# A change to a kernel

A Trainium2 kernel in Tile for eight cores. Each change is traced through the code before it is run; then its result is given, and at the end why.

## The reference

~~~python
import numpy as np
import jax
import jax.numpy as jnp
def _softmax(x, axis=-1):
    return jax.nn.softmax(x, axis=axis)
def _gelu(x):
    return jax.nn.gelu(x, approximate=True)
def _silu(x):
    return jax.nn.silu(x)
def _sigmoid(x):
    return jax.nn.sigmoid(x)
def _layernorm(x, axis=-1, eps=1e-05):
    m = jnp.mean(x, axis=axis, keepdims=True)
    v = jnp.var(x, axis=axis, keepdims=True)
    return (x - m) / jnp.sqrt(v + eps)
def _scatter_add(tgt, idx, src, axis=0):
    return tgt.at[idx].add(src)
def _segment_sum(src, seg, n):
    return jax.ops.segment_sum(src, seg, n)
kernel_name = 'mk_adaln_d1_jaxref_r8_9bf67d'
def setup_float32(seed: int=0):
    np.random.seed(seed)
    _w = jnp.asarray
    def _L0_attn_setup():
        import jax, jax.numpy as jnp
        import numpy as np
        DMODEL = 256
        HEADS = 16
        DHEAD = DMODEL // HEADS
        key = jax.random.key(0)
        ks = jax.random.split(key, 9)
        s = 0.02
        x = jax.random.normal(ks[0], (4, 256, DMODEL), dtype=jnp.float32)
        Wq = jax.random.normal(ks[1], (DMODEL, DMODEL), dtype=jnp.float32) * s
        bq = jax.random.normal(ks[2], (DMODEL,), dtype=jnp.float32) * s
        Wk = jax.random.normal(ks[3], (DMODEL, DMODEL), dtype=jnp.float32) * s
        bk = jax.random.normal(ks[4], (DMODEL,), dtype=jnp.float32) * s
        Wv = jax.random.normal(ks[5], (DMODEL, DMODEL), dtype=jnp.float32) * s
        bv = jax.random.normal(ks[6], (DMODEL,), dtype=jnp.float32) * s
        Wo = jax.random.normal(ks[7], (DMODEL, DMODEL), dtype=jnp.float32) * s
        bo = jax.random.normal(ks[8], (DMODEL,), dtype=jnp.float32) * s
        return {'x': x, 'Wq': Wq, 'bq': bq, 'Wk': Wk, 'bk': bk, 'Wv': Wv, 'bv': bv, 'Wo': Wo, 'bo': bo}
    _L0_attn_in = _L0_attn_setup()
    def _L0_ffn_setup():
        import jax, jax.numpy as jnp
        import numpy as np
        NUM_EXPERTS = 8
        TOP_K = 2
        EMB = 256
        MLP = 512
        B, S = (4, 128)
        key = jax.random.key(0)
        ks = jax.random.split(key, 5)
        scale_x = 1.0
        return {'x': jax.random.normal(ks[0], (B, S, EMB), dtype=jnp.float32), 'gate_kernel': jax.random.normal(ks[1], (EMB, NUM_EXPERTS), dtype=jnp.float32) / np.sqrt(EMB), 'w0_kernel': jax.random.normal(ks[2], (NUM_EXPERTS, EMB, MLP), dtype=jnp.float32) / np.sqrt(EMB), 'w1_kernel': jax.random.normal(ks[3], (NUM_EXPERTS, EMB, MLP), dtype=jnp.float32) / np.sqrt(EMB), 'wo_kernel': jax.random.normal(ks[4], (NUM_EXPERTS, MLP, EMB), dtype=jnp.float32) / np.sqrt(MLP)}
    _L0_ffn_in = _L0_ffn_setup()
    _L0_c = _w((lambda *s: np.random.randn(*s).astype(np.float32) * 0.05)(4, 256))
    _L0_wmod = _w((lambda *s: np.random.randn(*s).astype(np.float32) * 0.05)(256, 6 * 256) * 256 ** (-0.5))
    _d = {'L0_attn_x': _L0_attn_in['x'], 'L0_attn_Wq': _L0_attn_in['Wq'], 'L0_attn_bq': _L0_attn_in['bq'], 'L0_attn_Wk': _L0_attn_in['Wk'], 'L0_attn_bk': _L0_attn_in['bk'], 'L0_attn_Wv': _L0_attn_in['Wv'], 'L0_attn_bv': _L0_attn_in['bv'], 'L0_attn_Wo': _L0_attn_in['Wo'], 'L0_attn_bo': _L0_attn_in['bo'], 'L0_ffn_gate_kernel': _L0_ffn_in['gate_kernel'], 'L0_ffn_w0_kernel': _L0_ffn_in['w0_kernel'], 'L0_ffn_w1_kernel': _L0_ffn_in['w1_kernel'], 'L0_ffn_wo_kernel': _L0_ffn_in['wo_kernel'], 'L0_c': _L0_c, 'L0_wmod': _L0_wmod}
    _x0 = _d['L0_attn_x']
    _d['L0_attn_x'] = jax.random.normal(jax.random.fold_in(jax.random.key(0), 1), (4, 256, 256), dtype=_x0.dtype)
    del _x0
    return _d
def reference_float32(L0_attn_x, L0_attn_Wq, L0_attn_bq, L0_attn_Wk, L0_attn_bk, L0_attn_Wv, L0_attn_bv, L0_attn_Wo, L0_attn_bo, L0_ffn_gate_kernel, L0_ffn_w0_kernel, L0_ffn_w1_kernel, L0_ffn_wo_kernel, L0_c, L0_wmod):
    def _L0_attn_ref(x, Wq, bq, Wk, bk, Wv, bv, Wo, bo):
        import jax, jax.numpy as jnp
        import numpy as np
        DMODEL = 256
        HEADS = 16
        DHEAD = DMODEL // HEADS
        b, l, _ = x.shape
        q = (x @ Wq + bq).reshape(b, l, HEADS, DHEAD)
        k = (x @ Wk + bk).reshape(b, l, HEADS, DHEAD)
        v = (x @ Wv + bv).reshape(b, l, HEADS, DHEAD)
        a = jnp.einsum('blhd,bLhd->bhlL', q, k) * (1.0 / DHEAD)
        a = jax.nn.softmax(a, axis=-1)
        prefinal = jnp.einsum('bhlL,bLhd->blhd', a, v)
        out = prefinal.reshape(b, l, HEADS * DHEAD) @ Wo + bo
        return out
    def _L0_ffn_ref(x, gate_kernel, w0_kernel, w1_kernel, wo_kernel):
        import jax, jax.numpy as jnp
        import numpy as np
        NUM_EXPERTS = 8
        TOP_K = 2
        EMB = 256
        MLP = 512
        B, S = (4, 128)
        gate_logits = jnp.einsum('bsd,de->bse', x, gate_kernel)
        top_k_weights, top_k_indices = jax.lax.top_k(gate_logits, TOP_K)
        top_k_weights = jax.nn.softmax(top_k_weights.astype(jnp.float32), axis=-1).astype(x.dtype)
        one_hot = jax.nn.one_hot(top_k_indices, NUM_EXPERTS, dtype=x.dtype)
        combine = jnp.einsum('bsk,bske->bse', top_k_weights, one_hot)
        h0 = jnp.einsum('bsd,edm->bsem', x, w0_kernel)
        h1 = jnp.einsum('bsd,edm->bsem', x, w1_kernel)
        inter = jax.nn.silu(h0) * h1
        out = jnp.einsum('bse,bsem,emd->bsd', combine, inter, wo_kernel)
        return out
    x = L0_attn_x
    mod = (_silu(L0_c) @ L0_wmod).reshape(L0_c.shape[0], 6, 1, -1)
    sa, ca, ga, sb, cb, gb = (mod[:, 0], mod[:, 1], mod[:, 2], mod[:, 3], mod[:, 4], mod[:, 5])
    ga = (2 * (ga >= 0) - 1) * jnp.maximum(jnp.abs(ga), 0.25)
    gb = (2 * (gb >= 0) - 1) * jnp.maximum(jnp.abs(gb), 0.25)
    h = _layernorm(x, axis=-1) * (1 + ca) + sa
    x = x + ga * _L0_attn_ref(h, L0_attn_Wq, L0_attn_bq, L0_attn_Wk, L0_attn_bk, L0_attn_Wv, L0_attn_bv, L0_attn_Wo, L0_attn_bo)
    h = _layernorm(x, axis=-1) * (1 + cb) + sb
    x = x + gb * _L0_ffn_ref(h, L0_ffn_gate_kernel, L0_ffn_w0_kernel, L0_ffn_w1_kernel, L0_ffn_wo_kernel)
    return x
_drawn_inputs = setup_float32
def setup_float32(seed=0):
    import zlib
    import numpy as np
    out = dict(_drawn_inputs(seed))
    spreads = {}
    factors = {'L0_attn_Wq': 8.0,
     'L0_attn_bq': 8.0,
     'L0_attn_Wk': 8.0,
     'L0_attn_bk': 8.0,
     'L0_attn_Wv': 8.0,
     'L0_attn_bv': 8.0,
     'L0_attn_Wo': 8.0,
     'L0_attn_bo': 7.72}
    for name, (base, spread) in spreads.items():
        noise = np.random.default_rng([zlib.crc32(name.encode()), seed]).standard_normal(out[name].shape)
        drawn = base * np.exp(spread * noise) if base else spread * noise
        out[name] = jnp.asarray(drawn.astype(out[name].dtype))
    for name, factor in factors.items():
        out[name] = (out[name] * factor).astype(out[name].dtype)
    return out
def setup_inputs():
    return {k: jnp.asarray(v).astype(jnp.bfloat16) for k, v in setup_float32(0).items()}
def reference(**inputs):
    out = reference_float32(**{k: v.astype(jnp.float32) for k, v in inputs.items()})
    return jax.tree.map(lambda v: v.astype(jnp.bfloat16), out)
~~~

## The kernel

This version passes the check below.

~~~python
import concourse.bass as bass
from concourse import mybir
from concourse.libnrt import (
    PhysicalAddress,
    get_dma_mask_from_physical,
    logical_to_physical_core_id,
)
AF = mybir.ActivationFunctionType
ALU = mybir.AluOpType
AX = mybir.AxisListType
ET = mybir.EngineType
BF = mybir.dt.bfloat16
F32 = mybir.dt.float32
N_EXPERTS = 8
BANK = 2048
def input_shard_spec():
    batch = ("core_a", "core_b")
    return {"L0_attn_x": (batch, None, None), "L0_c": (batch, None)}
def kernel(tc, ins, outs):
    nc = tc.nc
    with (
        tc.sbuf_pool(name="sb", bufs=1) as sb,
        tc.psum_pool(name="ps", bufs=1) as ps,
        nc.allow_non_contiguous_dma(reason="bias and condition columns"),
        nc.allow_low_precision(reason="bf16 operands"),
    ):
        every = sb.tile([128, 8, 256], BF, name="every")
        with tc.manual_schedule(engines={ET.PE, ET.DVE, ET.Activation, ET.SP, ET.Pool}):
            mine, spid = compute(tc, nc, sb, ps, ins, outs)
        gather(tc, nc, every, mine, spid, outs[0])
def gather(tc, nc, every, mine, spid, out):
    with tc.collective(replica_groups=[list(range(8))], shared_outs=[every[:]], sems=1) as cc:
        (recv,) = cc.sems
        for arm in tc.SwitchCoreId([ET.Pool], n=256):
            rank = arm.logical % 8
            me = int(arm) % 128
            core = lambda r: logical_to_physical_core_id(arm.logical - rank + r, arm.node_id_4, trn_type="TRN2")
            if rank == 0:
                cc.wait_entry_barrier(synchronizes=[])
                total = sum(bin(get_dma_mask_from_physical(core(r), me)).count("1") for r in range(1, 8))
                cc.wait_inc(recv, total, acquire=[every[:]])
            else:
                pa = PhysicalAddress.from_phys(core(0))
                cc.remote_dma(
                    every[:, rank, :], mine[:], remote_sem=recv, pid=pa.pnc, routing_id=pa.rid,
                    dma_engine_mask=get_dma_mask_from_physical(me, core(0)),
                )
    o_view = out.rearrange("b (h p) d -> p (b h) d", p=128)
    nc.scalar.dma_start(out=o_view[:, 0, :], in_=mine[:])
    nc.sync.dma_start(out=o_view[:, 1:8, :], in_=every[:, 1:8, :], cond=spid == 0)
def rsqrt(dve, pool, out, var, tmp, mhalf):
    dve.tensor_scalar_add(tmp, var, 1e-5)
    pool.tensor_tensor(out, tmp, mhalf, op=ALU.pow)
def compute(tc, nc, sb, ps, ins, outs):
    pe, dve, act, pool = nc.tensor, nc.vector, nc.scalar, nc.gpsimd
    def bank(name, shape, b, dtype=F32):
        return ps.tile(shape, dtype, name=name, offset=b * BANK)
    def tile(name, shape, dtype=BF):
        return sb.tile(shape, dtype, name=name)
    x, c, wmod = ins["L0_attn_x"], ins["L0_c"], ins["L0_wmod"]
    x_sb = tile("x_sb", [128, 2, 256])
    nc.sync.dma_start(out=x_sb[:], in_=x[0].rearrange("(t p) d -> p t d", p=128))
    cT = tile("cT", [128, 2])
    act.dma_start(out=cT[:], in_=c[0].rearrange("(k p) -> p k", p=128))
    wm = tile("wm", [128, 2, 1536])
    wm_src = wmod.rearrange("(k p) n -> p k n", p=128)
    def load_mod(lo, hi):
        nc.sync.dma_start(out=wm[:, :, lo:hi], in_=wm_src[:, :, lo:hi])
    def load_w(name):
        t = tile("w" + name, [128, 2, 256])
        nc.sync.dma_start(out=t[:], in_=ins["L0_attn_W" + name].rearrange("(k p) n -> p k n", p=128))
        return t
    bpad = tile("bpad", [1, 2, 16, 32])
    brow = tile("brow", [1, 2, 256])
    def load_bpad(i, name):
        nc.sync.dma_start(out=bpad[:, i, :, 0:16], in_=ins["L0_attn_b" + name].rearrange("(h j) -> h j", j=16).unsqueeze(0))
    def load_b(i, name):
        nc.sync.dma_start(out=brow[:, i, :], in_=ins["L0_attn_b" + name][:].unsqueeze(0))
    warm = tile("warm", [128, 512])
    dve.memset(warm[:], 0.0)
    wq_pad = tile("wq_pad", [128, 2, 16, 32])
    wk_pad = tile("wk_pad", [128, 2, 16, 32])
    mpad = tile("mpad", [128, 4, 2, 4, 32])
    v_sb = tile("v_sb", [128, 2, 16, 17])
    one = tile("one", [1, 128])
    dve.memset(bpad[:, :, :, 16:32], 0.0)
    dve.memset(bpad[:, 1, :, 16:17], 1.0)
    dve.memset(one[:], 1.0)
    dve.memset(wk_pad[:], 0.0)
    dve.memset(wq_pad[:], 0.0)
    mhalf = tile("mhalf", [128, 2], F32)
    onef = tile("onef", [128, 1], F32)
    pool.memset(mhalf[:], -0.5)
    pool.memset(onef[:], 1.0)
    ident = tile("ident", [128, 128])
    pool.memset(ident[:], 1.0)
    pool.affine_select(
        out=ident[:], in_=ident[:], compare_op=ALU.is_equal, fill=0.0, base=0,
        pattern=[[-1, 128]], channel_multiplier=1,
    )
    pool.memset(mpad[:], 0.0)
    pool.memset(v_sb[:, :, :, 16:17], 1.0)
    ppid = pe.partition_id()
    load_mod(0, 512)
    wk = load_w("k")
    wq = load_w("q")
    load_bpad(1, "k")
    load_bpad(0, "q")
    wv = load_w("v")
    load_mod(512, 768)
    wo = load_w("o")
    load_b(0, "v")
    load_b(1, "o")
    load_mod(768, 1536)
    gate = tile("gate", [128, 2, 8])
    nc.sync.dma_start(out=gate[:], in_=ins["L0_ffn_gate_kernel"].rearrange("(k p) n -> p k n", p=128))
    w0s, w1s, wos = ([tile(f"{n}_{e}", [128, k, m]) for e in range(N_EXPERTS)] for n, k, m in (("w0", 2, 512), ("w1", 2, 512), ("wo", 4, 256)))
    def load_e(n, t, e):
        nc.sync.dma_start(out=t[e][:], in_=ins[f"L0_ffn_{n}_kernel"][e].rearrange("(k p) n -> p k n", p=128))
    for e in range(N_EXPERTS):
        load_e("w0", w0s, e)
        load_e("w1", w1s, e)
        if e < N_EXPERTS - 2:
            load_e("wo", wos, e)
        if e in (1, 2):
            load_e("wo", wos, N_EXPERTS - 3 + e)
    spid = nc.sync.partition_id()
    def warm_up(b, n, cols=512):
        w_ps = bank(f"warm_ps{b}", [128, 512], b)
        for _ in range(n):
            pe.matmul(w_ps[:, 0:cols], warm[:, 0:128], warm[:, 0:cols], start=True, stop=True)
    warm_up(7, 6)
    cth = tile("cth", [128, 2], F32)
    sc = tile("sc", [128, 2])
    act.activation(cth[:], cT[:], AF.Tanh, scale=0.5)
    st1 = tile("st1", [128, 2, 6], F32)
    mv1 = tile("mv1", [128, 2, 2], F32)
    rs1 = tile("rs1", [128, 2], F32)
    ve1 = tile("ve1", [128, 2], F32)
    for t in range(2):
        dve.bn_stats(st1[:, t, :], x_sb[:, t, :])
    for t in range(2):
        dve.bn_aggr(mv1[:, t, :], st1[:, t, :])
    rsqrt(dve, pool, rs1[:], mv1[:, :, 1], ve1[:], mhalf[:, 0:2])
    dve.scalar_tensor_tensor(sc[:], cth[:], 1.0, cT[:], op0=ALU.add, op1=ALU.mult)
    xc = tile("xc", [128, 2, 256])
    dg = tile("dg", [128, 2, 128])
    for t in range(2):
        dve.tensor_scalar(xc[:, t, :], x_sb[:, t, :], mv1[:, t, 0:1], None, op0=ALU.subtract)
    for t in range(2):
        dve.tensor_scalar(dg[:, t, :], ident[:], rs1[:, t : t + 1], None, op0=ALU.mult)
    sc_bc = tile("sc_bc", [128, 2, 128])
    pool.tensor_copy(sc_bc[:], sc[:].unsqueeze(2).broadcast_to([128, 2, 128]))
    modT_ps = bank("modT_ps", [128, 14], 0)
    def mod_cols(dst, j0, j1):
        for j in range(j0, j1):
            for k in range(2):
                pe.matmul(dst[:, j - j0 : j - j0 + 1], wm[:, k, j * 128 : j * 128 + 128], sc[:, k : k + 1], start=k == 0, stop=k == 1)
    mod_cols(modT_ps, 0, 4)
    modT = tile("modT", [128, 8], F32)
    act.mul(modT[:, 0:2], modT_ps[:, 0:2], 0.5)
    act.activation(modT[:, 2:4], modT_ps[:, 2:4], AF.Identity, scale=0.5, bias=onef[:])
    dve.tensor_copy(wk_pad[:, :, :, 0:16], wk[:].rearrange("p k (h j) -> p k h j", j=16))
    dve.tensor_copy(wq_pad[:, :, :, 0:16], wq[:].rearrange("p k (h j) -> p k h j", j=16))
    warm_up(7, 1)
    hT = tile("hT", [128, 2, 256])
    hT_ps = [bank(f"hT_ps{k}", [128, 256], 2 + k) for k in range(2)]
    for t in range(2):
        for k in (1, 0):
            pe.matmul(hT_ps[k][:, t * 128 : t * 128 + 128], xc[:, t, k * 128 : k * 128 + 128], dg[:, t, :], start=True, stop=True)
    act.activation(hT[:, 1, :], hT_ps[1][:], AF.Identity, scale=modT[:, 3:4], bias=modT[:, 1:2])
    dve.tensor_scalar(hT[:, 0, :], hT_ps[0][:], modT[:, 2:3], modT[:, 0:1], op0=ALU.mult, op1=ALU.add)
    for b in range(2):
        for ch in range(4):
            col = 4 + b * 4 + ch
            pe.matmul(modT_ps[:, col : col + 1], bpad[:, b, ch * 4 : ch * 4 + 4, :].rearrange("o h j -> o (h j)"), one[:, 0:1], start=True, stop=True)
    bcol = tile("bcol", [128, 10], F32)
    dve.tensor_copy(bcol[:, 0:8], modT_ps[:, 4:12])
    own = bass.ds((ppid % 2) * 128, 128)
    q_ps = bank("q_ps", [128, 4, 128], 1)
    k_ps = [bank(f"k_ps{ch}", [128, 256], 4 + ch) for ch in range(4)]
    q_sb = tile("q_sb", [128, 4, 128])
    k_sb = tile("k_sb", [128, 4, 256])
    def head_cols(w, k, ch):
        return w[:, k, ch * 4 : ch * 4 + 4, :].rearrange("p h j -> p (h j)")
    for u in range(2):
        chs = (2 * u, 2 * u + 1)
        for ch in chs:
            for k in range(2):
                pe.matmul(q_ps[:, ch, :], head_cols(wq_pad, k, ch), hT[:, k, own], start=k == 0, stop=k == 1)
        for ch in chs:
            for k in range(2):
                pe.matmul(k_ps[ch][:], head_cols(wk_pad, k, ch), hT[:, k, :], start=k == 0, stop=k == 1)
        for ch in chs:
            if u == 0:
                dve.tensor_scalar_add(k_sb[:, ch, :], k_ps[ch][:], bcol[:, 4 + ch : 5 + ch])
            act.activation(q_sb[:, ch, :], q_ps[:, ch, :], AF.Identity, bias=bcol[:, ch : ch + 1])
    for ch in (2, 3):
        act.activation(k_sb[:, ch, :], k_ps[ch][:], AF.Identity, bias=bcol[:, 4 + ch : 5 + ch])
    s_ps = [bank(f"s_ps{i}", [128, 2, 2, 256], 2 * i) for i in range(4)]
    def scores(u):
        for j in range(2):
            ch = 2 * u + j
            for gr in (0, 2, 3, 1):
                r = slice(32 * gr, 32 * gr + 32)
                pe.matmul(s_ps[2 * u + gr // 2][:, gr % 2, j, :], q_sb[r, ch, :], k_sb[r, ch, :], start=True, stop=True)
    scores(0)
    v_ps = bank("v_ps", [128, 2, 256], 4)
    for t in range(2):
        for k in range(2):
            pe.matmul(v_ps[:, t, :], hT[:, k, t * 128 : t * 128 + 128], wv[:, k, :], start=k == 0, stop=k == 1)
    act.copy(v_sb[:, :, :, 0:16], v_ps[:].rearrange("p t (h j) -> p t h j", j=16))
    graw = tile("graw", [128, 2, 256], F32)
    gs = tile("gs", [128, 2, 256], F32)
    gt = tile("gt", [128, 2, 256], F32)
    g = tile("g", [128, 2, 256], F32)
    wo_ga = tile("wo_ga", [128, 2, 256])
    bo_ga = tile("bo_ga", [1, 256])
    def gate_cols(g_ps, j):
        for k in range(2):
            pe.matmul(g_ps, sc_bc[:, k, :], wm[:, k, j * 256 : j * 256 + 256], start=k == 0, stop=k == 1)
    def clamp(i):
        pool.tensor_scalar(gs[:, i, :], graw[:, i, :], 0.0, 0.5, op0=ALU.is_ge, op1=ALU.subtract)
        pool.tensor_mul(gt[:, i, :], graw[:, i, :], gs[:, i, :])
        pool.tensor_scalar(gt[:, i, :], gt[:, i, :], 0.125, 4.0, op0=ALU.max, op1=ALU.mult)
        pool.tensor_mul(g[:, i, :], gt[:, i, :], gs[:, i, :])
    ga_ps = bank("ga_ps", [128, 256], 5)
    gate_cols(ga_ps[:], 2)
    act.mul(graw[:, 0, :], ga_ps[:], 0.5)
    clamp(0)
    pool.tensor_mul(wo_ga[:], wo[:], g[:, 0, :].unsqueeze(1).broadcast_to([128, 2, 256]))
    pool.tensor_mul(bo_ga[:], brow[:, 1, :], g[0:1, 0, :])
    qm = tile("qm", [128, 4, 128])
    pT = tile("pT", [128, 4, 2, 2, 2, 128])
    att = tile("att", [128, 2, 128])
    attT = tile("attT", [128, 2, 128])
    rsum = tile("rsum", [128, 4, 2, 2], F32)
    def row_max(i):
        s = i % 2
        m_out = mpad[:, i, :, 2 * s : 2 * s + 2, 16].rearrange("p j g -> p g j")
        dve.tensor_reduce(m_out, s_ps[i][:], axis=AX.X, op=ALU.max, negate=True)
    def shift(i):
        u, s = i // 2, i % 2
        m_ps = bank(f"m_ps{i}", [128, 2, 128], 2 * i)
        pe.matmul(m_ps[:], ident[:], q_sb[:, 2 * u : 2 * u + 2, :], start=True, stop=False, skip_group_check=True)
        for j in range(2):
            pe.matmul(m_ps[:, j, :], mpad[:, i, j].rearrange("p h j -> p (h j)"), ident[:], start=False, stop=True, skip_group_check=True)
        half = slice(64 * s, 64 * s + 64)
        act.copy(qm[half, 2 * u : 2 * u + 2, :], m_ps[half])
    def shifted(i):
        u, s = i // 2, i % 2
        st = bank(f"st_ps{i}", [128, 2, 2, 2, 128], 2 * i)
        for j in range(2):
            ch = 2 * u + j
            for kc in range(2):
                for gg in range(2):
                    gr = 2 * s + gg
                    r = slice(32 * gr, 32 * gr + 32)
                    pe.matmul(st[:, gg, j, kc, :], k_sb[r, ch, kc * 128 : kc * 128 + 128], qm[r, ch, :], start=True, stop=True)
        return st
    def probs(i, st):
        act.activation(pT[:, i], st[:], AF.Exp, scale=1.0 / 16.0)
    o_ps = {}
    def weighted(i):
        u, s = i // 2, i % 2
        o_ps[i] = bank(f"o_ps{i}", [128, 2, 2, 17], 2 * i)
        for j in range(2):
            for gg in range(2):
                h = (2 * u + j) * 4 + 2 * s + gg
                for kc in range(2):
                    pe.matmul(o_ps[i][:, j, gg, :], pT[:, i, gg, j, kc, :], v_sb[:, kc, h, :], start=kc == 0, stop=kc == 1)
    def normalize(i):
        u, s = i // 2, i % 2
        dve.reciprocal(rsum[:, i], o_ps[i][:, :, :, 16])
        a = att[:, u, :].rearrange("p (j s g d) -> p j s g d", j=2, s=2, g=2)[:, :, s]
        dve.tensor_mul(a, o_ps[i][:, :, :, 0:16], rsum[:, i].unsqueeze(3).broadcast_to([128, 2, 2, 16]))
    def att_transpose(u):
        t_ps = bank(f"t_ps{u}", [128, 128], 4 * u, BF)
        pe.transpose(t_ps[:], att[:, u, :], ident[:])
        dve.tensor_scalar_add(attT[:, u, :], t_ps[:], bcol[:, 8 + u : 9 + u])
    row_max(0)
    row_max(1)
    shift(0)
    scores(1)
    row_max(2)
    row_max(3)
    st0 = shifted(0)
    shift(1)
    probs(0, st0)
    st1_ = shifted(1)
    weighted(0)
    late = bank("late", [128, 262], 1)
    mod_cols(late[:, 256:260], 6, 10)
    for k in range(2):
        pe.matmul(late[:, 260 + k : 261 + k], brow[:, 0, k * 128 : k * 128 + 128], one[:, 0:1], start=True, stop=True)
    gate_cols(late[:, 0:256], 5)
    shift(2)
    probs(1, st1_)
    st2_ = shifted(2)
    x1 = bank("x1", [128, 256], 3)
    weighted(1)
    pe.matmul(x1[:], ident[:], x_sb[:, bass.ds(ppid % 2, 1), :].rearrange("p o d -> p (o d)"), start=True, stop=False)
    shift(3)
    probs(2, st2_)
    st3_ = shifted(3)
    probs(3, st3_)
    normalize(0)
    normalize(1)
    dve.tensor_copy(bcol[:, 8:10], late[:, 260:262])
    att_transpose(0)
    dve.tensor_scalar_mul(modT[:, 4:6], late[:, 256:258], 0.5)
    dve.tensor_scalar(modT[:, 6:8], late[:, 258:260], 0.5, 1.0, op0=ALU.mult, op1=ALU.add)
    dve.tensor_scalar_mul(graw[:, 1, :], late[:, 0:256], 0.5)
    weighted(2)
    normalize(2)
    pe.matmul(x1[:], one[:], bo_ga[:], start=False, stop=False)
    pe.matmul(x1[:], attT[:, 0, :], wo_ga[:, 0, :], start=False, stop=False)
    warm_up(5, 2)
    weighted(3)
    normalize(3)
    att_transpose(1)
    pe.matmul(x1[:], attT[:, 1, :], wo_ga[:, 1, :], start=False, stop=True)
    clamp(1)
    st2 = tile("st2", [128, 6], F32)
    mv2 = tile("mv2", [128, 2], F32)
    ve2 = tile("ve2", [128, 1], F32)
    rs2 = tile("rs2", [128, 1], F32)
    dve.bn_stats(st2[:], x1[:])
    dve.bn_aggr(mv2[:], st2[:])
    rsqrt(dve, pool, rs2[:], mv2[:, 1:2], ve2[:], mhalf[:, 0:1])
    junk = tile("junk", [128, 1], F32)
    act.activation(junk[:], onef[:], AF.Silu)
    xc2 = tile("xc2", [128, 256])
    dg2 = tile("dg2", [128, 128])
    h2T = tile("h2T", [128, 2, 128])
    dve.tensor_scalar(xc2[:], x1[:], mv2[:, 0:1], None, op0=ALU.subtract)
    dve.tensor_scalar(dg2[:], ident[:], rs2[:], None, op0=ALU.mult)
    warm_up(5, 5)
    h2_ps = [bank(f"h2_ps{k}", [128, 128], 2 * k) for k in range(2)]
    for k in (1, 0):
        pe.matmul(h2_ps[k][:], xc2[:, k * 128 : k * 128 + 128], dg2[:], start=True, stop=True)
    act.activation(h2T[:, 1, :], h2_ps[1][:], AF.Identity, scale=modT[:, 7:8], bias=modT[:, 5:6])
    dve.tensor_scalar(h2T[:, 0, :], h2_ps[0][:], modT[:, 6:7], modT[:, 4:5], op0=ALU.mult, op1=ALU.add)
    x1_sb = tile("x1_sb", [128, 256], F32)
    act.copy(x1_sb[:], x1[:])
    gb = g[:, 1, :]
    w2g = []
    for e in (N_EXPERTS - 2, N_EXPERTS - 1):
        w2g.append(tile(f"w2g_{e}", [128, 4, 256]))
        pool.tensor_mul(w2g[-1][:], wos[e][:], gb.unsqueeze(1).broadcast_to([128, 4, 256]))
    iota8 = tile("iota8", [128, 8], F32)
    for e in range(8):
        dve.memset(iota8[:, e : e + 1], float(e))
    h_banks = ((4, 5), (6, 7), (2, 3))
    its = {}
    hs = {}
    def hidden(e):
        b0, b1 = h_banks[e % 3]
        h0 = bank(f"h0_{e}", [128, 4, 128], b0)
        h1 = bank(f"h1_{e}", [128, 4, 128], b1)
        hs[e] = h0, h1
        for h, ws in ((h0, w0s), (h1, w1s)):
            for m in range(4):
                for k in range(2):
                    pe.matmul(h[:, m, :], ws[e][:, k, m * 128 : m * 128 + 128], h2T[:, k, :], start=k == 0, stop=k == 1)
    def gated(e):
        h0, h1 = hs[e]
        s0 = tile(f"s0_{e % 3}", [128, 4, 128])
        its[e] = tile(f"it_{e % 3}", [128, 4, 128])
        act.activation(s0[:], h0[:], AF.Silu)
        dve.tensor_mul(its[e][:], s0[:], h1[:])
    acc = tile("acc", [128, 256], F32)
    cw = tile("cw", [128, 8], F32)
    mine = tile("mine", [128, 256])
    def combine(e):
        y = bank(f"y_{e}", [128, 256], e % 2)
        w2 = w2g[e - N_EXPERTS + 2] if e >= N_EXPERTS - 2 else wos[e]
        for m in range(4):
            pe.matmul(y[:], its[e][:, m, :], w2[:, m, :], start=m == 0, stop=m == 3)
        if e == 0:
            dve.tensor_scalar_mul(acc[:], y[:], cw[:, 0:1])
        elif e < N_EXPERTS - 1:
            dve.scalar_tensor_tensor(acc[:], y[:], cw[:, e : e + 1], acc[:], op0=ALU.mult, op1=ALU.add)
        else:
            dve.scalar_tensor_tensor(mine[:], y[:], cw[:, e : e + 1], acc[:], op0=ALU.mult, op1=ALU.add)
    def routing():
        l_ps = bank("l_ps", [128, 8], 1)
        for k in range(2):
            pe.matmul(l_ps[:], h2T[:, k, :], gate[:, k, :], start=k == 0, stop=k == 1)
        lg = tile("lg", [128, 8], F32)
        top = tile("top", [128, 8], F32)
        idx = tile("idx", [128, 8], mybir.dt.uint32)
        idf = tile("idf", [128, 2], F32)
        dl = tile("dl", [128, 1], F32)
        th = tile("th", [128, 1], F32)
        w12 = tile("w12", [128, 2], F32)
        cw2 = tile("cw2", [128, 8], F32)
        dve.tensor_copy(lg[:], l_ps[:])
        dve.max(top[:], lg[:])
        dve.tensor_sub(dl[:], top[:, 0:1], top[:, 1:2])
        act.activation(th[:], dl[:], AF.Tanh, scale=0.5)
        dve.max_index(idx[:], top[:], lg[:])
        dve.tensor_copy(idf[:], idx[:, 0:2])
        dve.tensor_scalar(w12[:, 0:1], th[:], 0.5, 0.5, op0=ALU.mult, op1=ALU.add)
        dve.tensor_scalar(w12[:, 1:2], th[:], -0.5, 0.5, op0=ALU.mult, op1=ALU.add)
        dve.tensor_scalar(cw[:], iota8[:], idf[:, 0:1], w12[:, 0:1], op0=ALU.is_equal, op1=ALU.mult)
        dve.tensor_scalar(cw2[:], iota8[:], idf[:, 1:2], w12[:, 1:2], op0=ALU.is_equal, op1=ALU.mult)
        dve.tensor_add(cw[:], cw[:], cw2[:])
    hidden(0)
    routing()
    gated(0)
    hidden(1)
    gated(1)
    for e in range(2, N_EXPERTS):
        hidden(e)
        gated(e)
        combine(e - 2)
    dve.tensor_mul(acc[:], acc[:], gb)
    dve.tensor_add(acc[:], acc[:], x1_sb[:])
    combine(N_EXPERTS - 2)
    combine(N_EXPERTS - 1)
    return mine, spid
~~~

## The check

Each version is built for the chip and then run in the instruction-level simulator with its race detector on. The run must end, and the outputs must be finite and agree with the reference within bounds. A version can fail by a data race, a semaphore race, a deadlock, NaN or inf, wrong values, a read of memory that it has not written, or a refusal by the build. The simulator fills memory that was never written with NaN and refuses most reads of bytes that still belong to an earlier tile. Tile gives a tile its slot at its first write; tiles of one tag take their slots in the order in which the code first writes them, while other ready work may be reordered; a deadlock over slots is found when the kernel is built.

## Change 1, to the kernel above

~~~diff
--- before.py
+++ after.py
@@ -48,9 +48,9 @@
     o_view = out.rearrange("b (h p) d -> p (b h) d", p=128)
     nc.scalar.dma_start(out=o_view[:, 0, :], in_=mine[:])
     nc.sync.dma_start(out=o_view[:, 1:8, :], in_=every[:, 1:8, :], cond=spid == 0)
-def rsqrt(dve, pool, out, var, tmp, mhalf):
-    dve.tensor_scalar_add(tmp, var, 1e-5)
-    pool.tensor_tensor(out, tmp, mhalf, op=ALU.pow)
+def rsqrt(act, out, var, tmp, eps):
+    act.activation(tmp, var, AF.Ln, bias=eps)
+    act.activation(out, tmp, AF.Exp, scale=-0.5)
 def compute(tc, nc, sb, ps, ins, outs):
     pe, dve, act, pool = nc.tensor, nc.vector, nc.scalar, nc.gpsimd
     def bank(name, shape, b, dtype=F32):
@@ -82,16 +82,14 @@
     wk_pad = tile("wk_pad", [128, 2, 16, 32])
     mpad = tile("mpad", [128, 4, 2, 4, 32])
     v_sb = tile("v_sb", [128, 2, 16, 17])
-    one = tile("one", [1, 128])
+    one = tile("one", [1, 256])
     dve.memset(bpad[:, :, :, 16:32], 0.0)
     dve.memset(bpad[:, 1, :, 16:17], 1.0)
     dve.memset(one[:], 1.0)
     dve.memset(wk_pad[:], 0.0)
     dve.memset(wq_pad[:], 0.0)
-    mhalf = tile("mhalf", [128, 2], F32)
-    onef = tile("onef", [128, 1], F32)
-    pool.memset(mhalf[:], -0.5)
-    pool.memset(onef[:], 1.0)
+    eps = tile("eps", [128, 1], F32)
+    pool.memset(eps[:], 1e-5)
     ident = tile("ident", [128, 128])
     pool.memset(ident[:], 1.0)
     pool.affine_select(
@@ -106,8 +104,8 @@
     wq = load_w("q")
     load_bpad(1, "k")
     load_bpad(0, "q")
+    load_mod(512, 768)
     wv = load_w("v")
-    load_mod(512, 768)
     wo = load_w("o")
     load_b(0, "v")
     load_b(1, "o")
@@ -129,37 +127,40 @@
         w_ps = bank(f"warm_ps{b}", [128, 512], b)
         for _ in range(n):
             pe.matmul(w_ps[:, 0:cols], warm[:, 0:128], warm[:, 0:cols], start=True, stop=True)
-    warm_up(7, 6)
-    cth = tile("cth", [128, 2], F32)
+    warm_up(7, 4)
+    cex = tile("cex", [128, 2], F32)
+    cde = tile("cde", [128, 2], F32)
     sc = tile("sc", [128, 2])
-    act.activation(cth[:], cT[:], AF.Tanh, scale=0.5)
+    act.activation(cex[:], cT[:], AF.Exp, scale=-1.0)
     st1 = tile("st1", [128, 2, 6], F32)
     mv1 = tile("mv1", [128, 2, 2], F32)
+    ln1 = tile("ln1", [128, 2], F32)
     rs1 = tile("rs1", [128, 2], F32)
-    ve1 = tile("ve1", [128, 2], F32)
-    for t in range(2):
-        dve.bn_stats(st1[:, t, :], x_sb[:, t, :])
-    for t in range(2):
-        dve.bn_aggr(mv1[:, t, :], st1[:, t, :])
-    rsqrt(dve, pool, rs1[:], mv1[:, :, 1], ve1[:], mhalf[:, 0:2])
-    dve.scalar_tensor_tensor(sc[:], cth[:], 1.0, cT[:], op0=ALU.add, op1=ALU.mult)
+    dve.bn_stats(st1[:, 0, :], x_sb[:, 0, :])
+    dve.tensor_scalar(cde[:], cex[:], 3e38, 1.0, op0=ALU.min, op1=ALU.add)
+    dve.bn_stats(st1[:, 1, :], x_sb[:, 1, :])
+    dve.bn_aggr(mv1[:, 0, :], st1[:, 0, :])
+    dve.bn_aggr(mv1[:, 1, :], st1[:, 1, :])
+    rsqrt(act, rs1[:], mv1[:, :, 1], ln1[:], eps[:])
+    dve.reciprocal(cde[:], cde[:])
     xc = tile("xc", [128, 2, 256])
     dg = tile("dg", [128, 2, 128])
-    for t in range(2):
-        dve.tensor_scalar(xc[:, t, :], x_sb[:, t, :], mv1[:, t, 0:1], None, op0=ALU.subtract)
+    dve.tensor_scalar(xc[:, 0, :], x_sb[:, 0, :], mv1[:, 0, 0:1], None, op0=ALU.subtract)
+    dve.tensor_mul(sc[:], cde[:], cT[:])
+    dve.tensor_scalar(xc[:, 1, :], x_sb[:, 1, :], mv1[:, 1, 0:1], None, op0=ALU.subtract)
     for t in range(2):
         dve.tensor_scalar(dg[:, t, :], ident[:], rs1[:, t : t + 1], None, op0=ALU.mult)
     sc_bc = tile("sc_bc", [128, 2, 128])
     pool.tensor_copy(sc_bc[:], sc[:].unsqueeze(2).broadcast_to([128, 2, 128]))
-    modT_ps = bank("modT_ps", [128, 14], 0)
+    modT_ps = bank("modT_ps", [128, 4], 0)
     def mod_cols(dst, j0, j1):
         for j in range(j0, j1):
             for k in range(2):
                 pe.matmul(dst[:, j - j0 : j - j0 + 1], wm[:, k, j * 128 : j * 128 + 128], sc[:, k : k + 1], start=k == 0, stop=k == 1)
     mod_cols(modT_ps, 0, 4)
     modT = tile("modT", [128, 8], F32)
-    act.mul(modT[:, 0:2], modT_ps[:, 0:2], 0.5)
-    act.activation(modT[:, 2:4], modT_ps[:, 2:4], AF.Identity, scale=0.5, bias=onef[:])
+    act.copy(modT[:, 0:2], modT_ps[:, 0:2])
+    act.add(modT[:, 2:4], modT_ps[:, 2:4], 1.0)
     dve.tensor_copy(wk_pad[:, :, :, 0:16], wk[:].rearrange("p k (h j) -> p k h j", j=16))
     dve.tensor_copy(wq_pad[:, :, :, 0:16], wq[:].rearrange("p k (h j) -> p k h j", j=16))
     warm_up(7, 1)
@@ -170,12 +171,6 @@
             pe.matmul(hT_ps[k][:, t * 128 : t * 128 + 128], xc[:, t, k * 128 : k * 128 + 128], dg[:, t, :], start=True, stop=True)
     act.activation(hT[:, 1, :], hT_ps[1][:], AF.Identity, scale=modT[:, 3:4], bias=modT[:, 1:2])
     dve.tensor_scalar(hT[:, 0, :], hT_ps[0][:], modT[:, 2:3], modT[:, 0:1], op0=ALU.mult, op1=ALU.add)
-    for b in range(2):
-        for ch in range(4):
-            col = 4 + b * 4 + ch
-            pe.matmul(modT_ps[:, col : col + 1], bpad[:, b, ch * 4 : ch * 4 + 4, :].rearrange("o h j -> o (h j)"), one[:, 0:1], start=True, stop=True)
-    bcol = tile("bcol", [128, 10], F32)
-    dve.tensor_copy(bcol[:, 0:8], modT_ps[:, 4:12])
     own = bass.ds((ppid % 2) * 128, 128)
     q_ps = bank("q_ps", [128, 4, 128], 1)
     k_ps = [bank(f"k_ps{ch}", [128, 256], 4 + ch) for ch in range(4)]
@@ -183,33 +178,13 @@
     k_sb = tile("k_sb", [128, 4, 256])
     def head_cols(w, k, ch):
         return w[:, k, ch * 4 : ch * 4 + 4, :].rearrange("p h j -> p (h j)")
-    for u in range(2):
-        chs = (2 * u, 2 * u + 1)
-        for ch in chs:
-            for k in range(2):
-                pe.matmul(q_ps[:, ch, :], head_cols(wq_pad, k, ch), hT[:, k, own], start=k == 0, stop=k == 1)
-        for ch in chs:
-            for k in range(2):
-                pe.matmul(k_ps[ch][:], head_cols(wk_pad, k, ch), hT[:, k, :], start=k == 0, stop=k == 1)
-        for ch in chs:
-            if u == 0:
-                dve.tensor_scalar_add(k_sb[:, ch, :], k_ps[ch][:], bcol[:, 4 + ch : 5 + ch])
-            act.activation(q_sb[:, ch, :], q_ps[:, ch, :], AF.Identity, bias=bcol[:, ch : ch + 1])
-    for ch in (2, 3):
-        act.activation(k_sb[:, ch, :], k_ps[ch][:], AF.Identity, bias=bcol[:, 4 + ch : 5 + ch])
-    s_ps = [bank(f"s_ps{i}", [128, 2, 2, 256], 2 * i) for i in range(4)]
-    def scores(u):
-        for j in range(2):
-            ch = 2 * u + j
-            for gr in (0, 2, 3, 1):
-                r = slice(32 * gr, 32 * gr + 32)
-                pe.matmul(s_ps[2 * u + gr // 2][:, gr % 2, j, :], q_sb[r, ch, :], k_sb[r, ch, :], start=True, stop=True)
-    scores(0)
-    v_ps = bank("v_ps", [128, 2, 256], 4)
-    for t in range(2):
-        for k in range(2):
-            pe.matmul(v_ps[:, t, :], hT[:, k, t * 128 : t * 128 + 128], wv[:, k, :], start=k == 0, stop=k == 1)
-    act.copy(v_sb[:, :, :, 0:16], v_ps[:].rearrange("p t (h j) -> p t h j", j=16))
+    def bias_row(b, ch):
+        return bpad[:, b, ch * 4 : ch * 4 + 4, :].rearrange("o h j -> o (h j)")
+    for ch in range(4):
+        pe.matmul(k_ps[ch][:], bias_row(1, ch), one[:], start=True, stop=False, skip_group_check=True)
+    pe.matmul(q_ps[:], warm[:, 0:128], warm[:], start=True, stop=False, skip_group_check=True)
+    for ch in range(4):
+        pe.matmul(q_ps[:, ch, :], bias_row(0, ch), one[:, 0:128], start=False, stop=False, skip_group_check=True)
     graw = tile("graw", [128, 2, 256], F32)
     gs = tile("gs", [128, 2, 256], F32)
     gt = tile("gt", [128, 2, 256], F32)
@@ -224,12 +199,35 @@
         pool.tensor_mul(gt[:, i, :], graw[:, i, :], gs[:, i, :])
         pool.tensor_scalar(gt[:, i, :], gt[:, i, :], 0.125, 4.0, op0=ALU.max, op1=ALU.mult)
         pool.tensor_mul(g[:, i, :], gt[:, i, :], gs[:, i, :])
-    ga_ps = bank("ga_ps", [128, 256], 5)
+    ga_ps = bank("ga_ps", [128, 256], 0)
+    for ch in range(4):
+        for k in (1, 0):
+            pe.matmul(q_ps[:, ch, :], head_cols(wq_pad, k, ch), hT[:, k, own], start=False, stop=k == 0, skip_group_check=True)
+    for ch in range(4):
+        for k in (1, 0):
+            pe.matmul(k_ps[ch][:], head_cols(wk_pad, k, ch), hT[:, k, :], start=False, stop=k == 0, skip_group_check=True)
     gate_cols(ga_ps[:], 2)
-    act.mul(graw[:, 0, :], ga_ps[:], 0.5)
+    for u in range(2):
+        act.copy(q_sb[:, 2 * u : 2 * u + 2, :], q_ps[:, 2 * u : 2 * u + 2, :])
+        dve.tensor_copy(k_sb[:, 2 * u, :], k_ps[2 * u][:])
+        act.copy(k_sb[:, 2 * u + 1, :], k_ps[2 * u + 1][:])
+    act.copy(graw[:, 0, :], ga_ps[:])
     clamp(0)
     pool.tensor_mul(wo_ga[:], wo[:], g[:, 0, :].unsqueeze(1).broadcast_to([128, 2, 256]))
     pool.tensor_mul(bo_ga[:], brow[:, 1, :], g[0:1, 0, :])
+    s_ps = [bank(f"s_ps{i}", [128, 2, 2, 256], 2 * i) for i in range(4)]
+    def scores(u):
+        for j in range(2):
+            ch = 2 * u + j
+            for gr in (2, 3, 1, 0):
+                r = slice(32 * gr, 32 * gr + 32)
+                pe.matmul(s_ps[2 * u + gr // 2][:, gr % 2, j, :], q_sb[r, ch, :], k_sb[r, ch, :], start=True, stop=True)
+    scores(0)
+    v_ps = bank("v_ps", [128, 2, 256], 4)
+    for t in range(2):
+        for k in range(2):
+            pe.matmul(v_ps[:, t, :], hT[:, k, t * 128 : t * 128 + 128], wv[:, k, :], start=k == 0, stop=k == 1)
+    act.copy(v_sb[:, :, :, 0:16], v_ps[:].rearrange("p t (h j) -> p t h j", j=16))
     qm = tile("qm", [128, 4, 128])
     pT = tile("pT", [128, 4, 2, 2, 2, 128])
     att = tile("att", [128, 2, 128])
@@ -246,7 +244,10 @@
         for j in range(2):
             pe.matmul(m_ps[:, j, :], mpad[:, i, j].rearrange("p h j -> p (h j)"), ident[:], start=False, stop=True, skip_group_check=True)
         half = slice(64 * s, 64 * s + 64)
-        act.copy(qm[half, 2 * u : 2 * u + 2, :], m_ps[half])
+        if i == 3:
+            dve.tensor_copy(qm[half, 2 * u : 2 * u + 2, :], m_ps[half])
+        else:
+            act.copy(qm[half, 2 * u : 2 * u + 2, :], m_ps[half])
     def shifted(i):
         u, s = i // 2, i % 2
         st = bank(f"st_ps{i}", [128, 2, 2, 2, 128], 2 * i)
@@ -277,45 +278,45 @@
     def att_transpose(u):
         t_ps = bank(f"t_ps{u}", [128, 128], 4 * u, BF)
         pe.transpose(t_ps[:], att[:, u, :], ident[:])
-        dve.tensor_scalar_add(attT[:, u, :], t_ps[:], bcol[:, 8 + u : 9 + u])
+        dve.tensor_scalar_add(attT[:, u, :], t_ps[:], bvc[:, u : u + 1])
     row_max(0)
     row_max(1)
     shift(0)
     scores(1)
     row_max(2)
     row_max(3)
-    st0 = shifted(0)
+    probs(0, shifted(0))
     shift(1)
-    probs(0, st0)
-    st1_ = shifted(1)
+    s1 = shifted(1)
+    shift(2)
     weighted(0)
+    probs(1, s1)
+    s2 = shifted(2)
     late = bank("late", [128, 262], 1)
     mod_cols(late[:, 256:260], 6, 10)
     for k in range(2):
         pe.matmul(late[:, 260 + k : 261 + k], brow[:, 0, k * 128 : k * 128 + 128], one[:, 0:1], start=True, stop=True)
+    shift(3)
     gate_cols(late[:, 0:256], 5)
-    shift(2)
-    probs(1, st1_)
-    st2_ = shifted(2)
+    normalize(0)
+    probs(2, s2)
+    s3 = shifted(3)
     x1 = bank("x1", [128, 256], 3)
     weighted(1)
     pe.matmul(x1[:], ident[:], x_sb[:, bass.ds(ppid % 2, 1), :].rearrange("p o d -> p (o d)"), start=True, stop=False)
-    shift(3)
-    probs(2, st2_)
-    st3_ = shifted(3)
-    probs(3, st3_)
-    normalize(0)
+    pe.matmul(x1[:], one[:, 0:128], bo_ga[:], start=False, stop=False)
+    probs(3, s3)
+    bvc = tile("bvc", [128, 2], F32)
+    dve.tensor_copy(bvc[:], late[:, 260:262])
     normalize(1)
-    dve.tensor_copy(bcol[:, 8:10], late[:, 260:262])
     att_transpose(0)
-    dve.tensor_scalar_mul(modT[:, 4:6], late[:, 256:258], 0.5)
-    dve.tensor_scalar(modT[:, 6:8], late[:, 258:260], 0.5, 1.0, op0=ALU.mult, op1=ALU.add)
-    dve.tensor_scalar_mul(graw[:, 1, :], late[:, 0:256], 0.5)
+    dve.tensor_copy(modT[:, 4:6], late[:, 256:258])
+    dve.tensor_scalar_add(modT[:, 6:8], late[:, 258:260], 1.0)
+    dve.tensor_copy(graw[:, 1, :], late[:, 0:256])
+    pe.matmul(x1[:], attT[:, 0, :], wo_ga[:, 0, :], start=False, stop=False)
     weighted(2)
     normalize(2)
-    pe.matmul(x1[:], one[:], bo_ga[:], start=False, stop=False)
-    pe.matmul(x1[:], attT[:, 0, :], wo_ga[:, 0, :], start=False, stop=False)
-    warm_up(5, 2)
+    warm_up(5, 1)
     weighted(3)
     normalize(3)
     att_transpose(1)
@@ -323,31 +324,30 @@
     clamp(1)
     st2 = tile("st2", [128, 6], F32)
     mv2 = tile("mv2", [128, 2], F32)
-    ve2 = tile("ve2", [128, 1], F32)
+    ln2 = tile("ln2", [128, 1], F32)
     rs2 = tile("rs2", [128, 1], F32)
     dve.bn_stats(st2[:], x1[:])
     dve.bn_aggr(mv2[:], st2[:])
-    rsqrt(dve, pool, rs2[:], mv2[:, 1:2], ve2[:], mhalf[:, 0:1])
+    rsqrt(act, rs2[:], mv2[:, 1:2], ln2[:], eps[:])
     junk = tile("junk", [128, 1], F32)
-    act.activation(junk[:], onef[:], AF.Silu)
+    act.activation(junk[:], eps[:], AF.Silu)
     xc2 = tile("xc2", [128, 256])
     dg2 = tile("dg2", [128, 128])
     h2T = tile("h2T", [128, 2, 128])
     dve.tensor_scalar(xc2[:], x1[:], mv2[:, 0:1], None, op0=ALU.subtract)
     dve.tensor_scalar(dg2[:], ident[:], rs2[:], None, op0=ALU.mult)
-    warm_up(5, 5)
-    h2_ps = [bank(f"h2_ps{k}", [128, 128], 2 * k) for k in range(2)]
-    for k in (1, 0):
-        pe.matmul(h2_ps[k][:], xc2[:, k * 128 : k * 128 + 128], dg2[:], start=True, stop=True)
-    act.activation(h2T[:, 1, :], h2_ps[1][:], AF.Identity, scale=modT[:, 7:8], bias=modT[:, 5:6])
-    dve.tensor_scalar(h2T[:, 0, :], h2_ps[0][:], modT[:, 6:7], modT[:, 4:5], op0=ALU.mult, op1=ALU.add)
+    warm_up(5, 3)
+    for k in range(2):
+        h2_ps = bank(f"h2_ps{k}", [128, 128], 2 * k)
+        pe.matmul(h2_ps[:], xc2[:, k * 128 : k * 128 + 128], dg2[:], start=True, stop=True)
+        dve.tensor_scalar(h2T[:, k, :], h2_ps[:], modT[:, 6 + k : 7 + k], modT[:, 4 + k : 5 + k], op0=ALU.mult, op1=ALU.add)
     x1_sb = tile("x1_sb", [128, 256], F32)
     act.copy(x1_sb[:], x1[:])
     gb = g[:, 1, :]
-    w2g = []
-    for e in (N_EXPERTS - 2, N_EXPERTS - 1):
-        w2g.append(tile(f"w2g_{e}", [128, 4, 256]))
-        pool.tensor_mul(w2g[-1][:], wos[e][:], gb.unsqueeze(1).broadcast_to([128, 4, 256]))
+    w2g = {}
+    for e in (N_EXPERTS - 2, N_EXPERTS - 1, N_EXPERTS - 4, N_EXPERTS - 3):
+        w2g[e] = tile(f"w2g_{e}", [128, 4, 256])
+        pool.tensor_mul(w2g[e][:], wos[e][:], gb.unsqueeze(1).broadcast_to([128, 4, 256]))
     iota8 = tile("iota8", [128, 8], F32)
     for e in range(8):
         dve.memset(iota8[:, e : e + 1], float(e))
@@ -360,9 +360,8 @@
         h1 = bank(f"h1_{e}", [128, 4, 128], b1)
         hs[e] = h0, h1
         for h, ws in ((h0, w0s), (h1, w1s)):
-            for m in range(4):
-                for k in range(2):
-                    pe.matmul(h[:, m, :], ws[e][:, k, m * 128 : m * 128 + 128], h2T[:, k, :], start=k == 0, stop=k == 1)
+            for m, k in [(m, k) for m in range(4) for k in range(2)]:
+                pe.matmul(h[:, m, :], ws[e][:, k, m * 128 : m * 128 + 128], h2T[:, k, :], start=k == 0, stop=k == 1)
     def gated(e):
         h0, h1 = hs[e]
         s0 = tile(f"s0_{e % 3}", [128, 4, 128])
@@ -373,8 +372,8 @@
     cw = tile("cw", [128, 8], F32)
     mine = tile("mine", [128, 256])
     def combine(e):
-        y = bank(f"y_{e}", [128, 256], e % 2)
-        w2 = w2g[e - N_EXPERTS + 2] if e >= N_EXPERTS - 2 else wos[e]
+        y = bank(f"y_{e}", [128, 256], 2 if e == N_EXPERTS - 1 else e % 2)
+        w2 = w2g.get(e, wos[e])
         for m in range(4):
             pe.matmul(y[:], its[e][:, m, :], w2[:, m, :], start=m == 0, stop=m == 3)
         if e == 0:
@@ -383,40 +382,39 @@
             dve.scalar_tensor_tensor(acc[:], y[:], cw[:, e : e + 1], acc[:], op0=ALU.mult, op1=ALU.add)
         else:
             dve.scalar_tensor_tensor(mine[:], y[:], cw[:, e : e + 1], acc[:], op0=ALU.mult, op1=ALU.add)
-    def routing():
-        l_ps = bank("l_ps", [128, 8], 1)
-        for k in range(2):
-            pe.matmul(l_ps[:], h2T[:, k, :], gate[:, k, :], start=k == 0, stop=k == 1)
-        lg = tile("lg", [128, 8], F32)
-        top = tile("top", [128, 8], F32)
-        idx = tile("idx", [128, 8], mybir.dt.uint32)
-        idf = tile("idf", [128, 2], F32)
-        dl = tile("dl", [128, 1], F32)
-        th = tile("th", [128, 1], F32)
-        w12 = tile("w12", [128, 2], F32)
-        cw2 = tile("cw2", [128, 8], F32)
-        dve.tensor_copy(lg[:], l_ps[:])
-        dve.max(top[:], lg[:])
-        dve.tensor_sub(dl[:], top[:, 0:1], top[:, 1:2])
-        act.activation(th[:], dl[:], AF.Tanh, scale=0.5)
-        dve.max_index(idx[:], top[:], lg[:])
-        dve.tensor_copy(idf[:], idx[:, 0:2])
-        dve.tensor_scalar(w12[:, 0:1], th[:], 0.5, 0.5, op0=ALU.mult, op1=ALU.add)
-        dve.tensor_scalar(w12[:, 1:2], th[:], -0.5, 0.5, op0=ALU.mult, op1=ALU.add)
-        dve.tensor_scalar(cw[:], iota8[:], idf[:, 0:1], w12[:, 0:1], op0=ALU.is_equal, op1=ALU.mult)
-        dve.tensor_scalar(cw2[:], iota8[:], idf[:, 1:2], w12[:, 1:2], op0=ALU.is_equal, op1=ALU.mult)
-        dve.tensor_add(cw[:], cw[:], cw2[:])
+    l_ps = bank("l_ps", [128, 8], 1)
+    lg = tile("lg", [128, 8], F32)
+    top = tile("top", [128, 8], F32)
+    idx = tile("idx", [128, 8], mybir.dt.uint32)
+    idf = tile("idf", [128, 2], F32)
+    dl = tile("dl", [128, 1], F32)
+    th = tile("th", [128, 1], F32)
+    w12 = tile("w12", [128, 2], F32)
+    cw2 = tile("cw2", [128, 8], F32)
     hidden(0)
-    routing()
+    for k in range(2):
+        pe.matmul(l_ps[:], h2T[:, k, :], gate[:, k, :], start=k == 0, stop=k == 1)
+    dve.tensor_copy(lg[:], l_ps[:])
+    dve.max(top[:], lg[:])
     gated(0)
     hidden(1)
+    dve.tensor_sub(dl[:], top[:, 0:1], top[:, 1:2])
+    dve.max_index(idx[:], top[:], lg[:])
+    dve.tensor_copy(idf[:], idx[:, 0:2])
+    act.activation(th[:], dl[:], AF.Tanh, scale=0.5)
     gated(1)
+    dve.tensor_scalar(w12[:, 0:1], th[:], 0.5, 0.5, op0=ALU.mult, op1=ALU.add)
+    dve.tensor_scalar(w12[:, 1:2], th[:], -0.5, 0.5, op0=ALU.mult, op1=ALU.add)
+    dve.tensor_scalar(cw[:], iota8[:], idf[:, 0:1], w12[:, 0:1], op0=ALU.is_equal, op1=ALU.mult)
+    dve.tensor_scalar(cw2[:], iota8[:], idf[:, 1:2], w12[:, 1:2], op0=ALU.is_equal, op1=ALU.mult)
+    dve.tensor_add(cw[:], cw[:], cw2[:])
     for e in range(2, N_EXPERTS):
         hidden(e)
         gated(e)
         combine(e - 2)
-    dve.tensor_mul(acc[:], acc[:], gb)
-    dve.tensor_add(acc[:], acc[:], x1_sb[:])
+        if e == N_EXPERTS - 3:
+            dve.tensor_mul(acc[:], acc[:], gb)
+            dve.tensor_add(acc[:], acc[:], x1_sb[:])
     combine(N_EXPERTS - 2)
     combine(N_EXPERTS - 1)
     return mine, spid
~~~

### Trace

1. Hunks in the diff's order.
- `rsqrt`: becomes Ln then Exp on ScalarE.
- Constants: `one` grows to [1, 256], `mhalf` and `onef` go, `eps` [128, 1] F32 arrives.
- Loads: `load_mod(512, 768)` moves ahead of `wv`.
- Condition and first norm: `sc` from Exp, add, reciprocal; `ln1`, `cex`, `cde` new; `modT_ps` shrinks to 4 columns (bank 0).
- q/k: `bcol` removed, biases go by K=1 matmul into `k_ps` (banks 4-7) and `q_ps` (bank 1); `ga_ps` moves from bank 5 to bank 0.
- Scores: row-group order becomes (2, 3, 1, 0), placed after the gate.
- `shift(3)` evacuates on VectorE; the attention sequence is reordered; `bvc` replaces `bcol[:, 8:10]`.
- Second norm: `ln2`, and both `h2T` halves on VectorE.
- `w2g` becomes a dict over experts 6, 7, 4, 5; `y_7` moves to bank 2; `routing` is inlined; the gb and residual step moves into the loop.

2. Do removed names survive? `mhalf` and `onef` were read by `rsqrt`, the `modT` activation and `junk`; these now use `eps[:]` or `act.add(..., 1.0)`. `bcol` was read in the q/k evacuation and in `att_transpose`, which now reads `bvc`. `bvc` is assigned before `att_transpose(0)` is called, so the closure resolves. `eps` is written by `pool.memset(eps[:], 1e-5)` before any read. Nothing dangles.

3. Is the scale consistent? Before, `sc` = (tanh(c/2)+1)*c = 2 silu(c), halved at each reader. Now `cde` = 1 + exp(-c), its reciprocal times `cT` is silu(c). Readers: `act.copy(modT[:, 0:2])`, `act.add(modT[:, 2:4], ..., 1.0)`, `act.copy(graw[:, 0, :], ga_ps[:])`, and the three `late` reads. All five lost their 0.5. In `clamp`, `gs` = ±0.5, `gt` = 4·max(|g|/2, 0.125), times `gs` gives ±max(|g|, 0.25). This agrees with the reference.

4. The norm: Ln(var + 1e-5), then Exp(-0.5·ln) is the inverse square root. Variance is nonnegative, so the Ln argument is at least 1e-5. Bias is a [128, 1] F32 operand, which the Trainium skill (ScalarE page) allows per partition. `ln1` [128, 2] is written before Exp reads it. For `cex`, c is about 0.05, so no overflow arises. Finite.

5. Do the biases accumulate correctly? For k, each bank 4..7 gets `bias_row(1, ch)` [1, 128] against `one[:]` [1, 256] with start=True, covering all 256 columns and 128 partitions; then k=1 and k=0 add with start=False. For q, four slices share bank 1. A start on each slice would clear the bank's bits, but the code starts once, `pe.matmul(q_ps[:], warm[:, 0:128], warm[:], start=True, ...)`, a zero product over all 512 columns. Every later q matmul has start=False, so under the PSUM page's bit rule each adds. First slice: 0 + bias + k=1 + k=0. Last slice: same.

6. Operand shapes: `q_ps[:]` is [128, 4, 128] and `warm[:]` is [128, 512]; both hold 512 elements, one bank, K=128 and M=128. Whether the builder insists on equal dims instead of equal counts is not printed; it stays a small doubt. `warm` is memset before use.

7. Padding: bpad slot 16 of row 1 is 1.0, so `k_sb` row 16 of each head is 1 (weights pad there is 0). Slot 16 of row 0 is 0.0, so q row 16 is 0 until `mpad` adds -max. Slots 17-31 are 0 on both. The shift trick still holds, and the DMA fills 0:16 of both rows.

8. Bank 0 and 1 early: `modT_ps` is read by the two ACT lines before `gate_cols(ga_ps[:], 2)` is emitted. `ga_ps` and `q_ps` are read by `act.copy` lines placed before `scores(0)` first writes `s_ps0` (banks 0-1). `s_ps1` covers banks 2-3, where both `hT_ps` were read. `v_ps` takes bank 4 after `dve.tensor_copy(k_sb[:, 0, :], ...)`, and is copied out before `scores(1)` writes banks 4-7. No older tile is touched after its successor's first write.

9. Does the new score order put two row tiles into one bank? gr=2 goes to bank 2, gr=3 to bank 3, gr=1 to bank 1, gr=0 to bank 0; j=1 repeats the same banks with the same row groups. For u=1 the banks are 6, 7, 5, 4. Each row group keeps its own bank, so the row-tile collision of the PSUM page does not arise. The K=1 and K=128 matmuls into q share row group 0, and the TensorE page has matmuls complete in program order.

10. Can the attention order block?
- ACT: qm0, probs 0, qm1, qm2, probs 1, probs 2, probs 3.
- PE: shift 0, scores(1), shifted 0, shift 1, shifted 1, shift 2, weighted 0, shifted 2, late columns, shift 3, gate 5, shifted 3, weighted 1, x1.
- DVE: row_max 0 to 3, qm3, normalize 0, bvc, normalize 1.

shift 2 (bank 4) needs row_max(2), which needs scores(1), earlier on PE. shifted 2 needs qm2, which ACT issues before probs 1. qm3 on DVE needs PE shift 3, which has nothing behind DVE's copy. `late` (bank 1) needs probs 0; `x1` (bank 3) needs probs 1, whose PE input is earlier. Each wait points backwards.

11. `late` groups: columns 256-261 finish before `gate_cols(late[:, 0:256], 5)`, whose start clears bits but not data, and nothing adds to those columns later. `x1` opens with the identity, then bo_ga with `one[:, 0:128]` [1, 128] by [1, 256], attT 0, attT 1 with stop. Pool produces `bo_ga` from `clamp(0)`, which needs only `ga_ps` and loads. Bank 3 has no other tile meanwhile: o_ps1 is bank 2, warm_ps5 bank 5.

12. att: `att_transpose(0)` follows normalize 0 and 1, which write both s halves of `att[:, 0, :]`. `t_ps0` takes bank 0 after o_ps0 was read; `t_ps1` takes bank 4 after normalize(2). `warm_up(5, 1)` uses bank 5 after probs 2 freed `st_ps2`. `qm[64:128, 2:4]` from `m_ps[64:128]` keeps the partitions aligned.

13. Experts: `h2_ps` takes banks 0 and 2, both read out. `l_ps` in bank 1 first writes after `late` is done and is copied before `y_1`. `hidden(2)` takes banks 2, 3 after `x1_sb` and `xc2` read x1. `y_7` in bank 2 follows `h0_5` (5%3=2), consumed by `gated(5)`. With it tags, `gated(3)` rewrites it_0 after `combine(0)` at e=2.

14. Routing inlined: `dl`, `idx`, `idf` precede `th`'s consumers; `th` sits on ACT between the two Silus and waits on `dl`, which DVE issues before gated(1)'s multiply. No cycle. `cw` is complete before `combine(0)`.

15. Gate: at e=5 combine(3) ends, then acc·gb + x1_sb. combine(4) runs at e=6 with w2g[4], combine(5) at e=7, then 6 and 7, all pregated. Experts 0-3 are gated once, 4-7 once. The two added w2g tiles cost 4 KiB per partition; the space is far from its limit.

16. No step ends in a failure. The riskiest new access is the four q groups sharing bank 1; it closes on `pe.matmul(q_ps[:], warm[:, 0:128], warm[:], start=True, stop=False, ...)`, which sets every column once to zero. The remaining doubt is the builder's view of that line's shapes. The forecast is a pass.

Verdict before the run: it passes the check (chance of passing: 86 in 100).

### Result

The version passed the check.

## Why change 1 passed

A near version gave wrong values:

~~~text
AssertionError: relative error 3.585781e-02 > 2e-2
assert 0.03585781338906369 < 0.02
~~~

From that version to this one:

~~~diff
--- before.py
+++ after.py
@@ -183,6 +183,7 @@
     for ch in range(4):
         pe.matmul(k_ps[ch][:], bias_row(1, ch), one[:], start=True, stop=False, skip_group_check=True)
+    pe.matmul(q_ps[:], warm[:, 0:128], warm[:], start=True, stop=False, skip_group_check=True)
     for ch in range(4):
-        pe.matmul(q_ps[:, ch, :], bias_row(0, ch), one[:, 0:128], start=True, stop=False, skip_group_check=True)
+        pe.matmul(q_ps[:, ch, :], bias_row(0, ch), one[:, 0:128], start=False, stop=False, skip_group_check=True)
     graw = tile("graw", [128, 2, 256], F32)
     gs = tile("gs", [128, 2, 256], F32)
@@ -360,6 +361,6 @@
         hs[e] = h0, h1
         for h, ws in ((h0, w0s), (h1, w1s)):
-            for m, k in [(m, k) for k in range(2) for m in range(4)] if e == 0 and h is h0 else [(m, k) for m in range(4) for k in range(2)]:
-                pe.matmul(h[:, m, :], ws[e][:, k, m * 128 : m * 128 + 128], h2T[:, k, :], start=k == 0, stop=k == 1, skip_group_check=e == 0)
+            for m, k in [(m, k) for m in range(4) for k in range(2)]:
+                pe.matmul(h[:, m, :], ws[e][:, k, m * 128 : m * 128 + 128], h2T[:, k, :], start=k == 0, stop=k == 1)
     def gated(e):
         h0, h1 = hs[e]
~~~

The change folds the q biases into PSUM: four column groups of `q_ps` are open at once in bank 1, each with a bias, a k=1 and a k=0 matmul still to add. By the PSUM page, a start (`first_mm`) clears the written-bits of the whole 2 KiB bank on the quadrants it writes, not the data. A start per slice would therefore clear the earlier slices' bits, and their next matmul would overwrite the bias.

What keeps it right is the single opening product `pe.matmul(q_ps[:], warm[:, 0:128], warm[:], start=True, stop=False, skip_group_check=True)`. `warm` is zero, so all 512 columns become zero with bits set, and every later q matmul has `start=False` and adds. The k groups have a bank each, 4 to 7, so one start apiece is safe.

The near version put `start=True` on each of the four bias matmuls, so the biases of slices 0 to 2 were lost. It also interleaved the first `h0` as k outer, m inner with `start=k == 0`: four groups in one bank, where the starts for m = 1 to 3 drop the k=0 halves of m = 0 to 2. Each predicts a finite wrong result; the message reports a relative error of 3.585781e-02 against 2e-2. One run covers both, so their shares are not separated.

On a chip. No chip run of this version is shown, and a pass in the simulator leaves that open.

The trace in hindsight. The forecast was right, and step 5 decided it: one start over all of bank 1, then only adds.

Step 3 is false where it says "All five lost their 0.5": the readers it lists are six, three before the scores and three of `late`, and all six lost the factor, so its conclusion stands.

Step 10 lists the three engines' orders as the code has them. Its "Each wait points backwards" was shown for only some pairs; the pass bears it out.

Step 15's "the space is far from its limit" was stated with no sum formed; the build accepted it. The shape doubt of step 6, [128, 4, 128] against [128, 512], is settled for the builder. Step 13 did not discuss the expert loop order, m outer and k inner, which is the second place the near version differs.

To carry over. When several accumulation groups stay open in one PSUM bank, for instance after biases move into the matmul chain or k becomes the outer loop, check that only the first matmul in that bank and those quadrants carries start.
